# A change to a kernel

A Trainium2 kernel in Tile. Each change is traced through the code before it is run; then its result is given, and at the end why.

## The inputs

From the reference program:

~~~python
kernel_name = 'mk_adaln_ffn_d1_seqx_r4_f74301'
_drawn_inputs = setup_inputs
def setup_inputs(seed: int=0):
    np.random.seed(seed)
    _w = jnp.asarray
    def _rec_inputs():
        import jax
        import jax.numpy as jnp
        _rk = jax.random.key(seed)
        x = -1.394e-06 + 0.9999 * jax.random.normal(jax.random.fold_in(_rk, 1), (16, 256, 512), jnp.float32)
        _lenS = 256 - jax.random.randint(jax.random.fold_in(_rk, 7), (16,), 0, max(1, 256 // 4) + 1, jnp.int32)
        _lenS2 = 256 - jax.random.randint(jax.random.fold_in(_rk, 8), (16,), 0, max(1, 256 // 4) + 1, jnp.int32)
        cond_2048 = -0.00499425 + 1.0058 * jax.random.normal(jax.random.fold_in(_rk, 11), (16, 512), jnp.float32)
        return (x, cond_2048)
    x, cond_2048 = _rec_inputs()
    def _L0_cond_setup():
        import jax, jax.numpy as jnp
        import numpy as np
        B, T, D = (16, 128, 512)
        key = jax.random.key(seed)
        k0, k1, k2, k3 = jax.random.split(key, 4)
        scale = 1.0 / np.sqrt(D)
        return {'initial_state': jax.random.normal(k0, (B, D), jnp.float32), 'inputs': jax.random.normal(k1, (B, T, D), jnp.float32), 'W_ih': jax.random.normal(k2, (D, 3 * D), jnp.float32) * scale, 'W_hh': jax.random.normal(k3, (D, 3 * D), jnp.float32) * scale, 'b_ih': jnp.zeros((3 * D,), jnp.float32), 'b_hh': jnp.zeros((3 * D,), jnp.float32)}
    _L0_cond_all = _L0_cond_setup()
    _L0_cond_in = {k: v for k, v in _L0_cond_all.items() if k in ('W_ih', 'W_hh', 'b_ih', 'b_hh')}
    del _L0_cond_all
    def _L0_ffn_setup():
        import jax, jax.numpy as jnp
        import numpy as np
        IN_F, OUT_F = (512, 512)
        N_EXPERTS, RANK, TOP_K = (8, 128, 2)
        key = jax.random.key(seed)
        k_x, k_r, k_a, k_b = jax.random.split(key, 4)
        hidden_states = jax.random.normal(k_x, (4, 1024, IN_F), dtype=jnp.float32)
        router_w = jax.random.normal(k_r, (IN_F, N_EXPERTS), dtype=jnp.float32) * IN_F ** (-0.5)
        Wa = jax.random.normal(k_a, (N_EXPERTS, IN_F, RANK), dtype=jnp.float32) * IN_F ** (-0.5)
        Wb = jax.random.normal(k_b, (N_EXPERTS, RANK, OUT_F), dtype=jnp.float32) * RANK ** (-0.5)
        return {'hidden_states': hidden_states, 'router_w': router_w, 'Wa': Wa, 'Wb': Wb}
    _L0_ffn_all = _L0_ffn_setup()
    _L0_ffn_in = {k: v for k, v in _L0_ffn_all.items() if k in ('router_w', 'Wa', 'Wb')}
    del _L0_ffn_all
    return {'x': x, 'cond_2048': cond_2048, 'L0_cond_W_ih': _L0_cond_in['W_ih'], 'L0_cond_W_hh': _L0_cond_in['W_hh'], 'L0_cond_b_ih': _L0_cond_in['b_ih'], 'L0_cond_b_hh': _L0_cond_in['b_hh'], 'L0_ffn_router_w': _L0_ffn_in['router_w'], 'L0_ffn_Wa': _L0_ffn_in['Wa'], 'L0_ffn_Wb': _L0_ffn_in['Wb']}
def setup_inputs(seed=0):
    import zlib
    import numpy as np
    out = dict(_drawn_inputs(seed))
    spreads = {'L0_cond_b_ih': (0.0, 0.1), 'L0_cond_b_hh': (0.0, 0.1)}
    factors = {}
    for name, (base, spread) in spreads.items():
        noise = np.random.default_rng([zlib.crc32(name.encode()), seed]).standard_normal(out[name].shape)
        drawn = base * np.exp(spread * noise) if base else spread * noise
        out[name] = jnp.asarray(drawn.astype(out[name].dtype))
    for name, factor in factors.items():
        out[name] = (out[name] * factor).astype(out[name].dtype)
    return out
~~~

## The kernel

This version passes the check below.

~~~python
from contextlib import ExitStack
import concourse.bass as bass
import concourse.tile as tile
from concourse import mybir
from concourse.masks import make_identity, make_upper_triangular
from concourse._compat import with_exitstack
FP = mybir.dt.float32
I32 = mybir.dt.int32
ORDER = mybir.DependencyInfo(
    mybir.DependencyClass.NoSync, mybir.DependencyReason.DATA
)
SYNC = mybir.DependencyInfo(
    mybir.DependencyClass.Sync, mybir.DependencyReason.DATA
)
AF = mybir.ActivationFunctionType
ALU = mybir.AluOpType
AX = mybir.AxisListType
PSUM = bass.MemoryType.PSUM
P = 128
TS = 8
CHUNKS = [7, 11, 7, 4]
U = 64
LAG = 10
EARLY = list(range(82, 128, 4))
ROOM = {
    "ps": 3, "xg": 4, "wa": 3, "wb": 3, "xt": 2, "at": 2, "yg": 2, "xr": 3, "a": 1, "aT": 1,
    "hc": 1, "load": 2, "copy": 2, "turn": 2, "early": 2,
}
def keep_order(tc):
    last = {}
    for ins in list(tc.nc.cur_bb.bb.instructions):
        if ins.engine in last:
            tc.add_manual_dep(ins, last[ins.engine], ORDER, reason="order")
        last[ins.engine] = ins.name
@with_exitstack
def gru_moe_kernel(
    ctx: ExitStack,
    tc: tile.TileContext,
    x: bass.AP,
    cond: bass.AP,
    w_ih: bass.AP,
    w_hh: bass.AP,
    b_ih: bass.AP,
    b_hh: bass.AP,
    router_w: bass.AP,
    wa: bass.AP,
    wb: bass.AP,
    out: bass.AP,
):
    nc = tc.nc
    pe, dve, act, pool, sp = nc.tensor, nc.vector, nc.scalar, nc.gpsimd, nc.sync
    B, T, D = x.shape
    E, _, R = wa.shape
    NJ = D // P
    NQ = P // 32
    NB = T // TS
    NM = TS // 2
    G = 3 * D
    HE = E // 2
    NU = P // U
    def n_units(k):
        return (2 * P * k + (U - 1) * E) // U
    def slabs_of(k):
        return (n_units(k) + NU - 1) // NU
    const = ctx.enter_context(tc.tile_pool(name="const", bufs=1))
    xp = ctx.enter_context(tc.tile_pool(name="xp", bufs=2))
    xtp = ctx.enter_context(tc.tile_pool(name="xtp", bufs=3))
    stp = ctx.enter_context(tc.tile_pool(name="stp", bufs=3))
    rwp = ctx.enter_context(tc.tile_pool(name="rwp", bufs=2))
    chk = ctx.enter_context(tc.tile_pool(name="chk", bufs=2))
    slb = ctx.enter_context(tc.tile_pool(name="slb", bufs=4))
    dram = ctx.enter_context(
        tc.tile_pool(name="dram", bufs=2, space=bass.MemoryType.DRAM)
    )
    dramc = ctx.enter_context(
        tc.tile_pool(name="dramc", bufs=1, space=bass.MemoryType.DRAM)
    )
    moe = ctx.enter_context(tc.tile_pool(name="moe", bufs=2))
    ps_g = ctx.enter_context(tc.tile_pool(name="ps_g", bufs=1, space=PSUM))
    ps_b = ctx.enter_context(tc.tile_pool(name="ps_b", bufs=3, space=PSUM))
    ps_r = ctx.enter_context(tc.tile_pool(name="ps_r", bufs=1, space=PSUM))
    def big(name):
        return ps_b.tile([P, 512], FP, tag="big", name=name)
    xs = {}
    def load_x(i):
        xt = xp.tile([P, NM, P], FP, tag="x", name=f"x_{i}")
        for j in range(NJ):
            for s in range(2):
                p0 = 32 * j + 16 * s
                sp.dma_start(
                    xt[p0 : p0 + B],
                    x[:, i * TS + s : (i + 1) * TS : 2, j * P : (j + 1) * P],
                )
        xs[i] = xt
    load_x(0)
    h0 = const.tile([P, P], FP, name="h0")
    dve.memset(h0, 0.0)
    for j in range(NJ):
        act.dma_start(
            h0[32 * j + 16 : 32 * j + 32, :], cond[:, j * P : (j + 1) * P]
        )
    b_rows = {}
    for side, src in enumerate((b_ih, b_hh)):
        for g in (0, 2, 1):
            tag = ("xg", "wbg")[side]
            b_rows[side, g] = slb.tile(
                [1, D], FP, tag=tag, bufs=(4, 3)[side], name=f"b_{side}_{g}"
            )
            act.dma_start(b_rows[side, g], src[None, g * D : (g + 1) * D])
    def load_w(name, src):
        w = const.tile([P, NQ, G], FP, name=name)
        for q in range(NQ):
            for j in range(NJ):
                d0 = j * P + q * 32
                sp.dma_start(w[32 * j : 32 * j + 32, q, :], src[d0 : d0 + 32, :])
        return w
    wih = load_w("wih", w_ih)
    whh = load_w("whh", w_hh)
    load_x(1)
    wr_sb = const.tile([P, NQ, E], FP, name="wr_sb")
    wa_sb = const.tile([P, NQ, E, R], FP, name="wa_sb")
    wb_sb = const.tile([P, E, D], FP, name="wb_sb")
    zero = const.tile([P, 512], FP, name="zero")
    pool.memset(zero, 0.0)
    ones = const.tile([P, 1], FP, name="ones")
    pool.memset(ones, 1.0)
    half = const.tile([P, 1], FP, name="half")
    pool.memset(half, 0.5)
    ident = const.tile([P, P], FP, name="ident")
    make_identity(nc, ident)
    upper = const.tile([P, P], FP, name="upper")
    make_upper_triangular(nc, upper, val=1.0, diag=False)
    ones_sq = const.tile([P, P], FP, name="ones_sq")
    pool.memset(ones_sq, 1.0)
    KM = max(CHUNKS)
    SM = max(slabs_of(k) for k in CHUNKS)
    UM = NU * SM
    pages = const.tile([P, NU * KM], FP, name="pages")
    for k in range(NU * KM):
        pool.memset(pages[:, k : k + 1], float(U * k))
    count = const.tile([P, UM], FP, name="count")
    for k in range(UM):
        pool.memset(count[:, k : k + 1], float(k))
    before = const.tile([P, E, E], FP, name="before")
    pool.memset(before, 0.0)
    for e in range(1, E):
        pool.memset(before[:, e, 0:e], 1.0)
    x_slots = [
        dramc.tile([SM * P, D], FP, name=f"x_slots_{n}") for n in range(2)
    ]
    x_users = [[], []]
    n_slots = [max(slabs_of(k) for k in CHUNKS[n::2]) for n in range(2)]
    def clear(n, k):
        ins = sp.dma_start(x_slots[n][k * P : (k + 1) * P, :], zero).ins
        x_users[n].append(ins.name)
    hists = []
    for n in range(3):
        hist = const.tile([P, TS, NQ, 48], FP, name=f"hist_{n}")
        pool.memset(hist, 0.0)
        hists.append(hist)
    rt = ps_r.tile([P, 512], FP, name="rt")
    pe.matmul(rt, lhsT=zero[:, 0:P], rhs=zero, start=True, stop=True)
    banks = []
    for n in range(2):
        pair = []
        for what in ("rn", "z"):
            g = ps_g.tile([P, 512], FP, name=f"{what}_{n}")
            for j in range(NJ):
                pe.matmul(
                    g[32 * j : 32 * j + 32, :], lhsT=zero[:, 0:32], rhs=zero,
                    start=True, stop=True,
                )
            pair.append(g)
        banks.append(pair)
    bias = const.tile([P, 4, P], FP, name="bias")
    bias_ps = big("bias_ps")
    for n, parts in enumerate((((0, 0), (1, 0)), ((1, 2),), ((0, 2),), ((0, 1), (1, 1)))):
        for k, (side, g) in enumerate(parts):
            for j in range(NJ):
                pe.matmul(
                    bias_ps[32 * j : 32 * j + 32, n * P : (n + 1) * P],
                    lhsT=ones_sq[0:1, 0:32],
                    rhs=b_rows[side, g][:, j * P : (j + 1) * P],
                    start=(k == 0), stop=(k == len(parts) - 1),
                )
    act.copy(bias.rearrange("p g d -> p (g d)"), bias_ps)
    xts = {}
    early = {}
    seeds = []
    def seed(m):
        if m < T // 2:
            src = early.pop(m) if m in EARLY else bias
            for n, b in enumerate((src[:, 0:3, :], src[:, 3:4, :])):
                b = b.rearrange("p g d -> p (g d)")
                ins = act.copy(banks[m % 2][n][:, 0 : b.shape[1]], b).ins
                if seeds:
                    tc.add_manual_dep(ins, seeds[-1].name, SYNC, reason="seen")
                seeds.append(ins)
    def trans_x(m):
        if m < T // 2 and m not in EARLY:
            xt = xtp.tile([P, NQ, 32], FP, tag="xT", name=f"xT_{m}")
            dve.transpose(
                xt.rearrange("p q c -> p (q c)"), xs[m // NM][:, m % NM, :]
            )
            xts[m] = xt
    def gate_in(m, q, seen=None):
        if m in EARLY:
            return
        w = wih[:, q, :].rearrange("p (g j d) -> p g j d", g=3, j=NJ)
        rn, zb = banks[m % 2]
        for j in range(NJ):
            pe.matmul(
                rn[32 * j : 32 * j + 32, 0 : 3 * P].rearrange(
                    "p (g d) -> p g d", g=3
                )[:, 0:3:2, :],
                lhsT=xts[m][:, q, :], rhs=w[:, 0:3:2, j, :],
                start=False, stop=(q == NQ - 1), skip_group_check=True,
            )
        for j in range(NJ):
            ins = pe.matmul(
                zb[32 * j : 32 * j + 32, 0:P],
                lhsT=xts[m][:, q, :], rhs=w[:, 1, j, :],
                start=False, stop=(q == NQ - 1), skip_group_check=True,
            ).ins
            if seen is not None and j == 0:
                tc.add_manual_dep(ins, seen.name, SYNC, reason="seen")
    def softmax(i, lg, nrm):
        rn = moe.tile([P, 1], FP, tag="rn", name=f"rn_{i}")
        dve.tensor_scalar_max(rn, nrm, 2e-12)
        dve.reciprocal(rn, rn)
        ls = moe.tile([P, E], FP, tag="ls", name=f"ls_{i}")
        dve.tensor_scalar_mul(ls, lg[:, 0:E], rn)
        mx = moe.tile([P, 1], FP, tag="mx", name=f"mx_{i}")
        dve.reduce_max(mx, ls, axis=AX.X)
        dve.tensor_scalar_mul(mx, mx, -1.0)
        ex = moe.tile([P, E], FP, tag="ex", name=f"ex_{i}")
        sm = moe.tile([P, 1], FP, tag="sm", name=f"sm_{i}")
        act.activation(ex, ls, AF.Exp, bias=mx, accum_out=sm)
        return ex, sm
    def top2(i, ex, sm, mask, cb):
        pr = moe.tile([P, 14], FP, tag="pr", name=f"pr_{i}")
        pool.memset(pr[:, E:14], 2.0)
        rs = moe.tile([P, 1], FP, tag="rs", name=f"rs_{i}")
        dve.reciprocal(rs, sm)
        dve.tensor_scalar_mul(pr[:, 0:E], ex, rs)
        m8 = moe.tile([P, 8], FP, tag="m8", name=f"m8_{i}")
        dve.max(m8, pr)
        rp = moe.tile([P, 14], FP, tag="rp", name=f"rp_{i}")
        dve.match_replace(rp, m8, pr, -1.0)
        s2 = moe.tile([P, 1], FP, tag="s2", name=f"s2_{i}")
        dve.tensor_scalar(s2, m8[:, 6:7], m8[:, 7:8], 2.0, ALU.add, ALU.mult)
        dve.reciprocal(s2, s2)
        dve.tensor_scalar(mask, rp[:, 0:E], 0.0, None, ALU.is_lt)
        dve.scalar_tensor_tensor(cb, pr[:, 0:E], s2, mask, ALU.mult, ALU.mult)
    class Piece:
        def __init__(self, gap=1, cost=0.0, pe=(), then=(), takes="", gives=""):
            self.gap, self.cost = gap, cost
            self.pe, self.then = list(pe), list(then)
            self.takes, self.gives = takes.split(), gives.split()
    def tokens(h, q, c):
        b0 = 16 + 4 * c
        return h[:, :, q, b0 : b0 + 4].rearrange("p t b -> p b t")
    def router(h):
        for q in range(NQ):
            for c in range(NJ):
                pe.matmul(
                    rt[32 * c : 32 * c + E, 0:32].rearrange("p (b t) -> p b t", t=TS),
                    lhsT=wr_sb[:, q, :], rhs=tokens(h, q, c),
                    start=(q == 0), stop=(q == NQ - 1),
                )
    class Early:
        def __init__(self, m):
            self.m, self.x = m, None
        def load(self):
            m = self.m
            if self.x is not None:
                return
            self.x = slb.tile([P, D], FP, tag="yg1", bufs=2, name=f"xe_{m}")
            for j in range(NJ):
                for s in range(2):
                    p0 = 32 * j + 16 * s
                    sp.dma_start(
                        self.x[p0 : p0 + B, 0:P],
                        x[:, 2 * m + s, j * P : (j + 1) * P],
                    )
        def turn(self):
            self.xt = slb.tile([P, NQ, 32], FP, tag="at", bufs=2, name=f"xTe_{self.m}")
            dve.transpose(self.xt.rearrange("p q c -> p (q c)"), self.x[:, 0:P])
        def into(self, what, q):
            if what == "rn" and q == 0:
                self.ps = big(f"gi_{self.m}").rearrange("p (g d) -> p g d", g=4)
            w = wih[:, q, :].rearrange("p (g j d) -> p g j d", g=3, j=NJ)
            for j in range(NJ):
                g = self.ps[32 * j : 32 * j + 32]
                if what == "rn":
                    pe.matmul(
                        g[:, 0:3:2, :], lhsT=self.xt[:, q, :], rhs=w[:, 0:3:2, j, :],
                        start=(q == 0), stop=(q == NQ - 1),
                    )
                else:
                    pe.matmul(
                        g[:, 3, :], lhsT=self.xt[:, q, :], rhs=w[:, 1, j, :],
                        start=(q == 0), stop=(q == NQ - 1),
                    )
        def keep(self):
            gi = slb.tile([P, 4, P], FP, tag="yg0", bufs=2, name=f"ge_{self.m}")
            act.copy(gi[:, 0, :], self.ps[:, 0, :])
            act.copy(gi[:, 2:4, :], self.ps[:, 2:4, :])
            pool.tensor_copy(gi[:, 1, :], bias[:, 1, :])
            pool.tensor_add(gi[:, 0, :], gi[:, 0, :], bias[:, 0, :])
            pool.tensor_add(gi[:, 2:4, :], gi[:, 2:4, :], bias[:, 2:4, :])
            self.gi = gi
        def store(self):
            self.dram = dramc.tile([P, 4, P], FP, name=f"gd_{self.m}")
            sp.dma_start(self.dram, self.gi)
            at_step(2 * self.m - 16, self.back)
        def back(self):
            early[self.m] = moe.tile([P, 4, P], FP, tag="gl", name=f"gl_{self.m}")
            sp.dma_start(early[self.m], self.dram)
        def plan(self):
            pieces = [
                Piece(then=[("load",)], takes="early"),
                Piece(gap=2, then=[("turn",)], takes="at"),
            ] + [
                Piece(gap=0, cost=c, pe=[("into", what, q)])
                for what, c in (("rn", 0.43), ("z", 0.22))
                for q in range(NQ)
            ] + [Piece(then=[("store",)], gives="early")]
            pieces[2].gap, pieces[2].takes = 1, ["ps"]
            pieces[9].then, pieces[9].gives = [("keep",)], ["ps", "at"]
            return pieces
    earlies = [Early(m) for m in EARLY]
    for a in earlies[0:2]:
        a.load()
    for j in range(NJ):
        sp.dma_start(
            wr_sb[32 * j : 32 * j + 32, :, :],
            router_w[j * P : (j + 1) * P, :].rearrange("(q c) e -> c q e", c=32),
        )
        for q in range(NQ):
            d0 = j * P + q * 32
            sp.dma_start(
                wa_sb[32 * j : 32 * j + 32, q, :, :],
                wa[:, d0 : d0 + 32, :].rearrange("e c r -> c e r"),
            )
    sp.dma_start(wb_sb, wb.rearrange("e r f -> r e f"))
    class Chunk:
        def __init__(self, c, k):
            self.c, self.k = c, k
            self.n_slabs = slabs_of(k)
            self.mask = chk.tile([P, KM + 1, E], FP, tag="mask", name=f"mask_{c}")
            self.pre = chk.tile([P, KM + 1, E], FP, tag="pre", name=f"pre_{c}")
            self.cb = chk.tile([P, KM, E], FP, tag="cb", name=f"cb_{c}")
            pool.memset(self.pre[:, 0, :], 0.0)
            pool.memset(self.mask[:, k, :], 0.0)
            self.x = x_slots[c % 2]
            self.y = dramc.tile([self.n_slabs * P, D], FP, name=f"y_slots_{c}")
            self.rows = []
            self.scatters, self.loads = [], []
        def ranks(self):
            c, k = self.c, self.k
            ps = rt
            n = k * E
            pe.matmul(
                ps[:, 0 : n + E], lhsT=ones_sq,
                rhs=self.pre[:, 0 : k + 1, :].rearrange("p k e -> p (k e)"),
                start=True, stop=False,
            )
            pe.matmul(
                ps[:, 0 : n + E], lhsT=upper,
                rhs=self.mask[:, 0 : k + 1, :].rearrange("p k e -> p (k e)"),
                start=False, stop=True,
            )
            self.rank = chk.tile([P, KM + 1, E], FP, tag="rank", name=f"rk_{c}")
            dve.tensor_copy(
                self.rank[:, 0 : k + 1, :].rearrange("p k e -> p (k e)"),
                ps[:, 0 : n + E],
            )
        def places(self):
            c, k = self.c, self.k
            n = NU * k
            full = chk.tile([P, E, NU * KM], FP, tag="full", bufs=1, name=f"full_{c}")
            dve.tensor_tensor(
                full[:, :, 0:n],
                self.rank[:, k, :, None].broadcast_to([P, E, n]),
                pages[:, None, 0:n].broadcast_to([P, E, n]),
                ALU.is_gt,
            )
            t8 = chk.tile([P, E], FP, tag="t8", name=f"t8_{c}")
            dve.reduce_sum(t8, full[:, :, 0:n], axis=AX.X)
            self.t8 = t8
        def places2(self):
            c, k, t8 = self.c, self.k, self.t8
            tri = chk.tile([P, E, E], FP, tag="tri", name=f"tri_{c}")
            dve.tensor_tensor(
                tri, before, t8[:, None, :].broadcast_to([P, E, E]), ALU.mult
            )
            first = chk.tile([P, E], FP, tag="first", name=f"first_{c}")
            dve.reduce_sum(first, tri, axis=AX.X)
            slot = chk.tile([P, KM, E], FP, tag="slot", name=f"slot_{c}")
            sv = slot[:, 0:k, :]
            dve.scalar_tensor_tensor(
                sv, first[:, None, :].broadcast_to([P, k, E]), float(U),
                self.rank[:, 0:k, :], ALU.mult, ALU.add,
            )
            dve.scalar_tensor_tensor(
                sv, sv, 1.0, self.mask[:, 0:k, :], ALU.add, ALU.mult
            )
            self.first, self.sv = first, sv
        def places3(self):
            c, k, sv = self.c, self.k, self.sv
            self.hi = chk.tile([P, KM], FP, tag="hi", name=f"hi_{c}")
            dve.reduce_max(self.hi[:, 0:k], sv, axis=AX.X)
            lo = chk.tile([P, KM], FP, tag="lo", name=f"lo_{c}")
            dve.reduce_sum(lo[:, 0:k], sv, axis=AX.X)
            dve.tensor_sub(lo[:, 0:k], lo[:, 0:k], self.hi[:, 0:k])
            self.idx = []
            for v, what in ((self.hi, "ihi"), (lo, "ilo")):
                ix = chk.tile([P, KM], I32, tag=what, bufs=3, name=f"{what}_{c}")
                dve.tensor_scalar(
                    ix[:, 0:k], v[:, 0:k], -1.0, 0.0, ALU.add, ALU.max
                )
                self.idx.append(ix)
        def experts(self):
            c, S = self.c, NU * self.n_slabs
            end = chk.tile([P, E], FP, tag="end", name=f"end_{c}")
            dve.tensor_add(end, self.first, self.t8)
            past = chk.tile([P, UM, E - 1], FP, tag="past", bufs=1, name=f"past_{c}")
            dve.tensor_tensor(
                past[:, 0:S, :],
                end[:, None, 0 : E - 1].broadcast_to([P, S, E - 1]),
                count[:, 0:S, None].broadcast_to([P, S, E - 1]),
                ALU.is_le,
            )
            ef = chk.tile([P, UM], FP, tag="ef", name=f"ef_{c}")
            dve.reduce_sum(ef[:, 0:S], past[:, 0:S, :], axis=AX.X)
            self.expert = chk.tile([P, UM], I32, tag="expert", name=f"expert_{c}")
            dve.tensor_copy(self.expert[:, 0:S], ef[:, 0:S])
        def weights(self):
            c, k = self.c, self.k
            eq = chk.tile([P, KM, E], FP, tag="eq", name=f"eq_{c}")
            dve.tensor_tensor(
                eq[:, 0:k, :], self.sv,
                self.hi[:, 0:k, None].broadcast_to([P, k, E]), ALU.is_equal,
            )
            dve.tensor_mul(eq[:, 0:k, :], eq[:, 0:k, :], self.cb[:, 0:k, :])
            whi = chk.tile([P, KM], FP, tag="whi", bufs=3, name=f"whi_{c}")
            dve.reduce_sum(whi[:, 0:k], eq[:, 0:k, :], axis=AX.X)
            wlo = chk.tile([P, KM], FP, tag="wlo", bufs=3, name=f"wlo_{c}")
            dve.reduce_sum(wlo[:, 0:k], self.cb[:, 0:k, :], axis=AX.X)
            dve.tensor_sub(wlo[:, 0:k], wlo[:, 0:k], whi[:, 0:k])
            self.w = [whi, wlo]
        def fetch(self, k):
            ht = moe.tile([P, D], FP, tag="ht2", bufs=2, name=f"ht2_{self.c}_{k}")
            sp.dma_start(ht, self.rows[k].rearrange("b t d -> (b t) d"))
            self.ht = getattr(self, "ht", {})
            self.ht[k] = ht
        def scatter(self, k):
            for ix in self.idx:
                ins = pool.indirect_dma_start(
                    out=self.x[:, :],
                    out_offset=bass.IndirectOffsetOnAxis(ap=ix[:, k : k + 1], axis=0),
                    in_=self.ht[k][:, :],
                    in_offset=None,
                    bounds_check=SM * P - 1,
                    oob_is_err=False,
                ).ins
                key = f"scatter_{self.c}"
                if self.scatters:
                    tc.declare_no_dep(ins, group=key, reason="different slots")
                tc.add_to_no_dep_group(key, ins)
                for name in x_users[self.c % 2]:
                    tc.add_manual_dep(ins, name, SYNC, reason="slots")
                self.scatters.append(ins.name)
        def plan(self):
            k = self.k
            pieces = [
                Piece(gap=7, cost=0.9, pe=[("ranks",)],
                      then=[("places",), ("places2",)]),
                Piece(then=[("places3",)]),
                Piece(then=[("experts",)]),
                Piece(then=[("weights",)]),
            ] + [Piece() for _ in range(k - 2)]
            pieces[0].then[:0] = [("fetch", m) for m in range(2)]
            for m in range(k):
                pieces[2 + m].then.append(("scatter", m))
                if m + 2 < k:
                    pieces[2 + m].then.append(("fetch", m + 2))
            return pieces
    class Route:
        def __init__(self, i, hist, rows, chunk, k):
            self.i, self.hist, self.rows = i, hist, rows
            self.chunk, self.k = chunk, k
        def keep(self):
            hd = dram.tile([B, TS, D], FP, tag="H", bufs=14, name=f"H_{self.i}")
            for j in range(NJ):
                for s in range(2):
                    p0 = 32 * j + 16 * s
                    sp.dma_start(
                        hd[:, s:TS:2, j * P : (j + 1) * P],
                        self.rows[p0 : p0 + B, s:TS:2, :],
                    )
            self.chunk.rows.append(hd)
        def fetch(self):
            self.ht = moe.tile([P, D], FP, tag="ht", name=f"ht_{self.i}")
            sp.dma_start(
                self.ht, self.chunk.rows[self.k].rearrange("b t d -> (b t) d")
            )
        def logits(self):
            router(self.hist)
        def soft0(self):
            self.lg = moe.tile([P, 32], FP, tag="lgs", name=f"lg_{self.i}")
            dve.transpose(self.lg, rt[:, 0:32])
        def norm(self):
            i = self.i
            ss = moe.tile([P, 1], FP, tag="ss", name=f"ss_{i}")
            act.activation(self.ht, self.ht, AF.Square, accum_out=ss)
            self.nrm = moe.tile([P, 1], FP, tag="nrm", name=f"nrm_{i}")
            pool.tensor_tensor(self.nrm, ss, half, ALU.pow)
        def soft1(self):
            self.ex, self.sm = softmax(self.i, self.lg, self.nrm)
        def soft2(self):
            ch, k = self.chunk, self.k
            top2(self.i, self.ex, self.sm, ch.mask[:, k, :], ch.cb[:, k, :])
            pool.tensor_add(ch.pre[:, k + 1, :], ch.pre[:, k, :], ch.mask[:, k, :])
        def plan(self):
            return [
                Piece(then=[("keep",)]),
                Piece(cost=0.35, pe=[("logits",)], then=[("fetch",), ("soft0",)]),
                Piece(gap=2, then=[("norm",)]),
                Piece(then=[("soft1",)]),
                Piece(then=[("soft2",)]),
            ]
    class Slab:
        def __init__(self, chunk, n):
            self.chunk, self.n = chunk, n
            self.name = f"{chunk.c}_{n}"
        def load(self):
            n, ch = self.n, self.chunk
            self.xg = slb.tile([P, P // 32, P], FP, tag="xg", name=f"xg_{self.name}")
            for j in range(NJ):
                ins = sp.dma_start(
                    self.xg[32 * j : 32 * j + 32],
                    ch.x[n * P : (n + 1) * P, j * P : (j + 1) * P].rearrange(
                        "(g s) d -> s g d", s=32
                    ),
                ).ins
                for name in ch.scatters:
                    tc.add_manual_dep(ins, name, SYNC, reason="slots")
                ch.loads.append(ins.name)
            if n == ch.n_slabs - 1:
                x_users[ch.c % 2] = ch.loads
        def expert(self, u):
            k = NU * self.n + u
            return pool.value_load(
                self.chunk.expert[0:1, k : k + 1], min_val=0, max_val=E - 1
            )
        def weights_a(self):
            self.wa = slb.tile(
                [P, NU, NQ, R], FP, tag="wag", bufs=3, name=f"wag_{self.name}"
            )
            for u in range(NU):
                e = self.expert(u)
                pool.tensor_copy(
                    self.wa[:, u, :, :],
                    wa_sb[:, :, bass.ds(e, 1), :].rearrange("p q e r -> p (q e) r"),
                )
        def weights_b(self):
            self.wb = slb.tile([P, NU, D], FP, tag="wbg", bufs=3, name=f"wbg_{self.name}")
            for u in range(NU):
                e = self.expert(u)
                pool.tensor_copy(
                    self.wb[:, u, :],
                    wb_sb[:, bass.ds(e, 1), :].rearrange("p e f -> p (e f)"),
                )
        def turn(self):
            self.xt = slb.tile([P, NQ, P], FP, tag="xgT", bufs=2, name=f"xgT_{self.name}")
            dve.transpose(
                self.xt.rearrange("p q (g s) -> p g q s", s=32),
                self.xg.rearrange("p g (q c) -> p g q c", c=32),
            )
        def down(self, u):
            if u == 0:
                self.ps = big(f"at_ps_{self.name}")
            us = slice(U * u, U * u + U)
            for q in range(NQ):
                for c in range(NJ):
                    c32 = slice(32 * c, 32 * c + 32)
                    pe.matmul(
                        self.ps[c32, us], lhsT=self.wa[:, u, q, c32],
                        rhs=self.xt[:, q, us], start=(q == 0), stop=(q == NQ - 1),
                    )
        def mid(self):
            self.at = slb.tile([P, P], FP, tag="at", bufs=2, name=f"at_{self.name}")
            act.copy(self.at, self.ps[:, 0:P])
        def up(self, n):
            if n == 0:
                self.ps = big(f"y_ps_{self.name}")
            half = slice(n * (D // 2), (n + 1) * (D // 2))
            for c in range(NJ):
                c32 = slice(32 * c, 32 * c + 32)
                pe.matmul(
                    self.ps[c32, half], lhsT=self.at[:, c32],
                    rhs=self.wb[:, 32 * c // U, half],
                    start=True, stop=True,
                )
        def store(self):
            n = self.n
            y = slb.tile([P, D], FP, tag="y", bufs=2, name=f"y_{self.name}")
            act.copy(y, self.ps)
            sp.dma_start(self.chunk.y[n * P : (n + 1) * P, :], y)
        def plan(self):
            return [
                Piece(then=[("load",)], takes="xg load", gives="load"),
                Piece(gap=2, then=[("weights_a",)], takes="wa copy", gives="copy"),
                Piece(then=[("weights_b",)], takes="wb copy", gives="copy"),
                Piece(then=[("turn",)], takes="xt turn", gives="xg turn"),
                Piece(cost=0.45, pe=[("down", 0)], takes="ps"),
                Piece(gap=0, cost=0.45, pe=[("down", 1)], then=[("mid",)],
                      takes="at", gives="ps xt wa"),
                Piece(cost=0.43, pe=[("up", 0)], takes="ps"),
                Piece(gap=0, cost=0.43, pe=[("up", 1)], then=[("store",)],
                      gives="ps wb at"),
            ]
    class Combine:
        def __init__(self, i, chunk, k):
            self.i, self.chunk, self.k = i, chunk, k
        def load(self):
            i, ch = self.i, self.chunk
            self.xr = moe.tile([P, D], FP, tag="xr", bufs=3, name=f"xr_{i}")
            sp.dma_start(self.xr, x[:, i * TS : (i + 1) * TS, :])
            self.y = []
            for n, ix in enumerate(ch.idx):
                y = slb.tile([P, D], FP, tag=f"yg{n}", bufs=2, name=f"yg_{i}_{n}")
                pool.indirect_dma_start(
                    out=y[:, :],
                    out_offset=None,
                    in_=ch.y[:, :],
                    in_offset=bass.IndirectOffsetOnAxis(
                        ap=ix[:, self.k : self.k + 1], axis=0
                    ),
                    bounds_check=ch.n_slabs * P - 1,
                    oob_is_err=False,
                )
                self.y.append(y)
        def add(self, n):
            i, k, o = self.i, self.k, self.xr
            dve.scalar_tensor_tensor(
                o, self.y[n], self.chunk.w[n][:, k : k + 1], o, ALU.mult, ALU.add
            )
            if n:
                sp.dma_start(out[:, i * TS : (i + 1) * TS, :], o)
        def plan(self):
            return [
                Piece(then=[("load",)], takes="xr yg"),
                Piece(gap=3, then=[("add", 0)], takes="turn", gives="turn"),
                Piece(then=[("add", 1)], takes="turn", gives="turn xr yg"),
            ]
    class Moe:
        def __init__(self, i, hist):
            self.i, self.hist = i, hist
            self.ps = {}
        def prep(self):
            i = self.i
            self.hc = moe.tile([P, NQ, P], FP, tag="hc", bufs=1, name=f"hc_{i}")
            for q in range(NQ):
                pool.tensor_copy(
                    self.hc[:, q, :].rearrange("p (b t) -> p b t", t=TS),
                    self.hist[:, :, q, 16:32].rearrange("p t b -> p b t"),
                )
            self.sq = moe.tile([P, NQ, P], FP, tag="ht", name=f"sq_{i}")
            pool.tensor_mul(self.sq, self.hc, self.hc)
        def load(self):
            i = self.i
            self.xr = moe.tile([P, D], FP, tag="xr", bufs=3, name=f"xr_{i}")
            sp.dma_start(self.xr, x[:, i * TS : (i + 1) * TS, :])
        def route(self):
            router(self.hist)
            for q in range(NQ):
                for c in range(NJ):
                    pe.matmul(
                        rt[32 * c : 32 * c + 1, 32:64],
                        lhsT=ones, rhs=self.sq[:, q, 32 * c : 32 * c + 32],
                        start=(q == 0), stop=(q == NQ - 1),
                    )
        def soft1(self):
            i = self.i
            self.lg = moe.tile([P, 2, 32], FP, tag="lg", name=f"lg_{i}")
            dve.transpose(self.lg.rearrange("p n e -> p (n e)"), rt[:, 0:64])
            self.nrm = moe.tile([P, 1], FP, tag="nrm", name=f"nrm_{i}")
            pool.tensor_tensor(self.nrm, self.lg[:, 1, 0:1], half, ALU.pow)
        def soft2(self):
            self.ex, self.sm = softmax(self.i, self.lg[:, 0, :], self.nrm)
        def soft3(self):
            i = self.i
            mask = moe.tile([P, E], FP, tag="mask", name=f"mask_b{i}")
            self.cb = moe.tile([P, E], FP, tag="cb", name=f"cb_b{i}")
            top2(i, self.ex, self.sm, mask, self.cb)
            self.a, self.aT = {}, {}
        def down(self, s, q):
            if q == 0:
                self.ps["a", s] = big(f"a_ps_{self.i}_{s}")
            for c in range(NJ):
                c32 = slice(32 * c, 32 * c + 32)
                pe.matmul(
                    self.ps["a", s][c32, :],
                    lhsT=self.hc[:, q, c32],
                    rhs=wa_sb[:, q, s * HE : (s + 1) * HE, :].rearrange(
                        "p e r -> p (e r)"
                    ),
                    start=(q == 0),
                    stop=(q == NQ - 1),
                )
        def scale(self, s):
            e4 = slice(s * HE, (s + 1) * HE)
            self.a[s] = moe.tile([P, HE, R], FP, tag="ht", name=f"a_{self.i}_{s}")
            dve.tensor_mul(
                self.a[s],
                self.ps.pop(("a", s)).rearrange("p (e r) -> p e r", e=HE),
                self.cb[:, e4, None].broadcast_to([P, HE, R]),
            )
        def trans(self, s):
            ps = big(f"aT_ps_{self.i}_{s}")
            for k in range(HE):
                pe.transpose(
                    ps[:, k * P : (k + 1) * P], self.a[s][:, k, :], ident
                )
            self.ps["t", s] = ps
        def evict(self, s):
            self.aT[s] = moe.tile([P, HE, P], FP, tag="ht2", name=f"aT_{self.i}_{s}")
            act.copy(
                self.aT[s].rearrange("p e t -> p (e t)"),
                self.ps.pop(("t", s)),
            )
        def up(self, e):
            if e == 0:
                self.ps["o"] = big(f"o_ps_{self.i}")
            for c in range(NJ):
                c32 = slice(32 * c, 32 * c + 32)
                pe.matmul(
                    self.ps["o"][c32, :],
                    lhsT=self.aT[e // HE][:, e % HE, c32],
                    rhs=wb_sb[:, e, :],
                    start=(e == 0),
                    stop=(e == E - 1),
                )
        def store(self):
            i = self.i
            dve.tensor_add(self.xr, self.ps.pop("o"), self.xr)
            sp.dma_start(out[:, i * TS : (i + 1) * TS, :], self.xr)
        def plan(self):
            pieces = [
                Piece(then=[("prep",)], takes="hc a"),
                Piece(cost=0.6, pe=[("route",)], then=[("soft1",)], gives="a"),
                Piece(cost=0.86, pe=[("down", 0, 0)], then=[("soft2",)], takes="ps"),
                Piece(cost=0.86, pe=[("down", 0, 1)], then=[("soft3",)], takes="a"),
                Piece(gap=0, cost=0.86, pe=[("down", 0, 2)]),
                Piece(gap=0, cost=0.86, pe=[("down", 0, 3)], then=[("scale", 0)],
                      gives="ps"),
            ] + [Piece(gap=0, cost=0.86, pe=[("down", 1, q)]) for q in range(NQ)] + [
                Piece(cost=0.6, pe=[("trans", 0)], then=[("evict", 0)],
                      takes="ps aT", gives="ps"),
                Piece(cost=0.6, pe=[("trans", 1)], then=[("evict", 1)],
                      takes="ps", gives="ps a hc"),
            ] + [Piece(gap=0, cost=0.86, pe=[("up", e)]) for e in range(E)]
            pieces[6].takes = ["ps"]
            pieces[9].then, pieces[9].gives = [("scale", 1)], ["ps"]
            pieces[12].gap, pieces[12].takes = 1, ["ps"]
            pieces[14].then, pieces[14].takes = [("load",)], ["xr"]
            pieces[19].then, pieces[19].gives = [("store",)], "ps aT xr".split()
            return pieces
    def h_in(hist, t):
        return hist[:, t, :, 0:32] if t % 2 == 0 else hist[:, t, :, 16:48]
    def step(i, t, hT, hrow, rows, first=None):
        rn, zb = banks[(i * NM + t // 2) % 2]
        def new(what, bufs=3):
            return stp.tile([P, P], FP, tag=what, bufs=bufs, name=f"{what}_{i}_{t}")
        def w(q, j):
            return whh[:, q, :].rearrange("p (g j d) -> p g j d", g=3, j=NJ)[:, :, j, :]
        def into_rn(q):
            for j in range(NJ):
                pe.matmul(
                    rn[32 * j : 32 * j + 32, 0 : 2 * P].rearrange(
                        "p (g d) -> p g d", g=2
                    ),
                    lhsT=hT[:, q, :], rhs=w(q, j)[:, 0:3:2, :],
                    start=False, stop=(q == NQ - 1), skip_group_check=True,
                )
        def into_z(q):
            for j in range(NJ):
                pe.matmul(
                    zb[32 * j : 32 * j + 32, 0:P],
                    lhsT=hT[:, q, :], rhs=w(q, j)[:, 1, :],
                    start=False, stop=(q == NQ - 1), skip_group_check=True,
                )
        if first is not None:
            for q in range(NQ):
                first(q)
                into_rn(q)
                into_z(q)
        else:
            for q in range(NQ):
                into_rn(q)
        r = new("r", 4)
        act.activation(r, rn[:, 0:P], AF.Tanh, scale=0.5)
        if first is None:
            for q in range(NQ):
                into_z(q)
        z = new("z", 4)
        seen = act.activation(z, zb[:, 0:P], AF.Tanh, scale=0.5).ins
        n = new("n")
        dve.scalar_tensor_tensor(n, r, 1.0, rn[:, P : 2 * P], ALU.add, ALU.mult)
        dve.scalar_tensor_tensor(n, n, 0.5, rn[:, 2 * P : 3 * P], ALU.mult, ALU.add)
        act.activation(n, n, AF.Tanh)
        zh = new("zh", 2)
        dve.scalar_tensor_tensor(zh, z, 1.0, hrow, ALU.add, ALU.mult)
        m = new("m", 2)
        dve.scalar_tensor_tensor(m, z, 1.0, n, ALU.subtract, ALU.mult)
        hn = rows[:, t, :]
        dve.scalar_tensor_tensor(hn, zh, 0.5, m, ALU.mult, ALU.subtract)
        hist = hists[i % 3]
        lo = 16 if t % 2 == 0 else 0
        dve.transpose(
            hist[:, t, :, lo : lo + 32], hn.rearrange("p (q c) -> p q c", q=NQ)
        )
        return h_in(hist, t), seen
    def back(hT, name):
        hrow = stp.tile([P, P], FP, tag="h", name=name)
        dve.transpose(hrow.rearrange("p (q c) -> p q c", q=NQ), hT)
        return hrow
    dve.tensor_scalar_mul(h0, h0, 2.0)
    h0T = const.tile([P, NQ, 48], FP, name="h0T")
    pool.memset(h0T, 0.0)
    dve.transpose(h0T[:, :, 0:32], h0.rearrange("p (q c) -> p q c", q=NQ))
    hT = h0T[:, :, 16:48]
    hrow = back(hT, "h_first")
    trans_x(0)
    trans_x(1)
    seed(0)
    seed(1)
    for m, q in [(0, q) for q in range(NQ)] + [(1, q) for q in range(NQ - 1)]:
        gate_in(m, q)
    def arrive(q):
        cut = 2 * D
        dve.tensor_scalar_mul(whh[:, q, 0:cut], whh[:, q, 0:cut], 0.5)
        act.mul(whh[:, q, cut:G], whh[:, q, cut:G], 0.5)
        if q:
            idle = big(f"idle_{q}")
            for _ in range(2):
                for j in range(NJ):
                    pe.matmul(
                        idle[32 * j : 32 * j + 32, :], lhsT=zero[:, 0:32], rhs=zero,
                        start=True, stop=True,
                    )
    agents = []
    starts = {}
    room = dict(ROOM)
    ends = [TS * sum(CHUNKS[: c + 1]) for c in range(len(CHUNKS))]
    ready = [e + LAG + k for e, k in zip(ends, CHUNKS)]
    n_slabs = [slabs_of(k) for k in CHUNKS]
    def at_step(n, make):
        starts.setdefault(n, []).append(make)
    def begin(agent, rank, by=None):
        agent.place, agent.by = rank, by
        agent.todo = agent.plan()
        agent.since = now
        agents.append(agent)
        agents.sort(key=lambda a: a.place)
    chunks = []
    def slabs(c):
        ch = chunks[c]
        by = ready[c + 1] + 5 if c + 1 < len(CHUNKS) else T + 2
        ch.left = n_slabs[c]
        for n in range(n_slabs[c]):
            begin(Slab(ch, n), 1 + c, by)
    def combines(ch):
        k0 = ends[ch.c] // TS - ch.k
        for n in range(ch.k):
            at_step(
                now + 1 + n * (3 if now < T - TS else 1),
                lambda n=n: begin(Combine(k0 + n, ch, n), 8),
            )
    for c, k in enumerate(CHUNKS):
        at_step(ends[c] - k * TS, lambda c=c, k=k: chunks.append(Chunk(c, k)))
        at_step(ready[c], lambda c=c: slabs(c))
    at_step(2, lambda: [begin(a, 20) for a in earlies])
    for n in range(2):
        for k in range(n_slots[n]):
            at_step(6 + k + n * n_slots[0], lambda n=n, k=k: clear(n, k))
    credit = 0.0
    def choose(spare):
        nonlocal credit
        rates = {}
        for a in agents:
            if a.by is not None:
                rates[a.by] = rates.get(a.by, 0.0) + sum(p.cost for p in a.todo)
        credit += sum(r / max(1, by - now) for by, r in rates.items())
        credit = min(credit, 1.3) if now <= T else 3.5
        spent = 0.0
        picked = []
        stuck = set()
        for a in agents:
            gap = now - a.since
            while a.todo and a.todo[0].gap <= gap:
                p = a.todo[0]
                key = (a.place, len(a.todo)) if a.place else None
                if key in stuck or any(room[x] < 1 for x in p.takes):
                    break
                if p.cost and a.by is not None:
                    if spent + p.cost > spare and credit < 0.5 * p.cost:
                        break
                    credit -= p.cost
                if isinstance(a, Early) and spent + p.cost > spare:
                    break
                spent += p.cost
                for x in p.takes:
                    room[x] -= 1
                picked.append((a, p))
                a.todo.pop(0)
                a.since = now
                gap = 0
            if a.todo and a.place:
                stuck.add((a.place, len(a.todo)))
        return picked
    def advance(phase, picked):
        for a, p in picked:
            for what, *args in (p.then if phase else p.pe):
                getattr(a, what)(*args)
            if phase:
                for x in p.gives:
                    room[x] += 1
        if phase:
            for a in [a for a in agents if not a.todo]:
                agents.remove(a)
                if isinstance(a, Slab):
                    a.chunk.left -= 1
                    if not a.chunk.left:
                        combines(a.chunk)
    def new_rows(i):
        rows = rwp.tile([P, TS, P], FP, tag="rows", name=f"rows_{i}")
        dve.memset(rows[0:1, 0, 0:1], 0.0)
        return rows
    n_sparse = sum(CHUNKS)
    now = 0
    rows_next = new_rows(0)
    for i in range(NB):
        rows, rows_next = rows_next, None
        for t in range(TS):
            for make in starts.pop(now, []):
                make()
            now += 1
            m = i * NM + t // 2
            hT, seen = step(i, t, hT, hrow, rows, arrive if now == 1 else None)
            if m == 0:
                if t == 0:
                    gate_in(1, NQ - 1, seen)
            elif m + 1 < T // 2:
                q = 0 if t % 2 == 0 else 2
                gate_in(m + 1, q)
                gate_in(m + 1, q + 1, seen)
            picked = choose(1.8 if m + 1 in EARLY else 0.5)
            advance(0, picked)
            hrow = back(hT, f"h_{i}_{t}")
            advance(1, picked)
            if t % 2 == 0:
                trans_x(m + 2)
            else:
                seed(m + 2)
            if t == 3 and i + 2 < NB:
                load_x(i + 2)
            if t == TS - 2:
                rows_next = new_rows(i + 1)
        if i < n_sparse:
            ch = chunks[-1]
            k = i - (ends[ch.c] // TS - ch.k)
            begin(Route(i, hists[i % 3], rows, ch, k), 0)
            if k == ch.k - 1:
                begin(ch, 0)
        else:
            begin(Moe(i, hists[i % 3]), 10 + i, T + 4)
    while agents or starts:
        for make in starts.pop(now, []):
            make()
        now += 1
        picked = choose(0.0)
        advance(0, picked)
        advance(1, picked)
    keep_order(tc)
_INS = [
    "x",
    "cond_2048",
    "L0_cond_W_ih",
    "L0_cond_W_hh",
    "L0_cond_b_ih",
    "L0_cond_b_hh",
    "L0_ffn_router_w",
    "L0_ffn_Wa",
    "L0_ffn_Wb",
]
_OUTS = [((16, 256, 512), "float32")]
def kernel(**inputs):
    import numpy as _np
    import concourse.bacc as _bacc
    import concourse.tile as _tile
    from concourse import mybir as _mybir
    from concourse.bass_utils import run_bass_kernel_spmd as _run
    nc = _bacc.Bacc("TRN2", target_bir_lowering=False, num_devices=1)
    arrays, args = {}, []
    for name in _INS:
        a = _np.ascontiguousarray(inputs[name])
        arrays[f"in_{name}_dram"] = a
        args.append(
            nc.dram_tensor(
                f"in_{name}_dram", a.shape, _mybir.dt.from_np(a.dtype), kind="ExternalInput"
            ).ap()
        )
    for i, (shape, dtype) in enumerate(_OUTS):
        dt = _mybir.dt.from_np(_np.dtype(dtype))
        args.append(nc.dram_tensor(f"out_{i}_dram", shape, dt, kind="ExternalOutput").ap())
    with _tile.TileContext(nc) as tc:
        gru_moe_kernel(tc, *args)
    r = _run(nc, [arrays], core_ids=[0])
    got = tuple(r.results[0][f"out_{i}_dram"] for i in range(len(_OUTS)))
    return got[0]
~~~

## The check

Each version is built for the chip and then run in the instruction-level simulator with its race detector on. The run must end, and the outputs must be finite and agree with the reference within bounds. A version can fail by a data race, a semaphore race, a deadlock, NaN or inf, wrong values, a read of memory that it has not written, or a refusal by the build. The simulator fills memory that was never written with NaN and refuses most reads of bytes that still belong to an earlier tile. Tile gives a tile its slot at its first write; tiles of one tag take their slots in the order in which the code first writes them, while other ready work may be reordered; a deadlock over slots is found when the kernel is built.

## Change 1, to the kernel above

~~~diff
--- before.py
+++ after.py
@@ -18,10 +18,10 @@
 PSUM = bass.MemoryType.PSUM
 P = 128
 TS = 8
-CHUNKS = [7, 11, 7, 4]
+CHUNKS = [6, 9, 7, 4, 3]
 U = 64
 LAG = 10
-EARLY = list(range(82, 128, 4))
+EARLY = list(range(104, 128, 2))
 ROOM = {
     "ps": 3, "xg": 4, "wa": 3, "wb": 3, "xt": 2, "at": 2, "yg": 2, "xr": 3, "a": 1, "aT": 1,
     "hc": 1, "load": 2, "copy": 2, "turn": 2, "early": 2,
@@ -313,7 +313,7 @@
         def store(self):
             self.dram = dramc.tile([P, 4, P], FP, name=f"gd_{self.m}")
             sp.dma_start(self.dram, self.gi)
-            at_step(2 * self.m - 16, self.back)
+            at_step(2 * self.m - 10, self.back)
         def back(self):
             early[self.m] = moe.tile([P, 4, P], FP, tag="gl", name=f"gl_{self.m}")
             sp.dma_start(early[self.m], self.dram)
@@ -416,7 +416,7 @@
             dve.tensor_sub(lo[:, 0:k], lo[:, 0:k], self.hi[:, 0:k])
             self.idx = []
             for v, what in ((self.hi, "ihi"), (lo, "ilo")):
-                ix = chk.tile([P, KM], I32, tag=what, bufs=3, name=f"{what}_{c}")
+                ix = chk.tile([P, KM], I32, tag=what, bufs=4, name=f"{what}_{c}")
                 dve.tensor_scalar(
                     ix[:, 0:k], v[:, 0:k], -1.0, 0.0, ALU.add, ALU.max
                 )
@@ -444,9 +444,9 @@
                 self.hi[:, 0:k, None].broadcast_to([P, k, E]), ALU.is_equal,
             )
             dve.tensor_mul(eq[:, 0:k, :], eq[:, 0:k, :], self.cb[:, 0:k, :])
-            whi = chk.tile([P, KM], FP, tag="whi", bufs=3, name=f"whi_{c}")
+            whi = chk.tile([P, KM], FP, tag="whi", bufs=4, name=f"whi_{c}")
             dve.reduce_sum(whi[:, 0:k], eq[:, 0:k, :], axis=AX.X)
-            wlo = chk.tile([P, KM], FP, tag="wlo", bufs=3, name=f"wlo_{c}")
+            wlo = chk.tile([P, KM], FP, tag="wlo", bufs=4, name=f"wlo_{c}")
             dve.reduce_sum(wlo[:, 0:k], self.cb[:, 0:k, :], axis=AX.X)
             dve.tensor_sub(wlo[:, 0:k], wlo[:, 0:k], whi[:, 0:k])
             self.w = [whi, wlo]
~~~

### Trace

1. The diff, in order.
 - `CHUNKS` becomes [6, 9, 7, 4, 3]. This drives KM, SM, UM, `x_slots`, `ends`, `ready` and every `chk` tile width that uses KM or UM.
 - `EARLY` becomes 104..126 step 2. It touches tags yg1, at, yg0 and gl, and the DRAM tiles `gd_*`.
 - `back` is scheduled at 2m-10 instead of 2m-16 (tag gl, two slots).
 - ihi and ilo go to bufs=4.
 - whi and wlo go to bufs=4.

2. Sums. 6+9+7+4+3 = 29 and 7+11+7+4 = 29, so `n_sparse` and the three Moe blocks stay. `ends` = 48, 120, 176, 208, 232; `ready` = 64, 139, 193, 222, 245. With `n_units` = (256k+504)//64, the units are 31, 43, 35, 23, 19 and the slabs 16, 22, 18, 12, 10. SM falls from 26 to 22 and KM from 11 to 9. In `ranks` the matmul width is at most 72+8 = 80 columns, inside one 512-column bank.

3. Space. pages, count, past, full and the other KM tiles shrink. The four added slots are 36 bytes of data each per partition. Growth is small, so no sum is needed.

4. Is every `x_slots` row written before a load? `n_slots` = [max(16,18,10), max(22,12)] = [18, 22]. Clears fall on steps 6..23 and 24..45. The first scatter of chunk 0 follows step 48+8. Loads read n_slabs*128 rows, within the cleared rows. Rows left from two chunks earlier are finite.

5. Does k=3 break `Chunk.plan`? There are 4+(3-2) = 5 pieces. Scatters sit at pieces 2, 3 and 4; fetches 0 and 1 at piece 0, fetch 2 at piece 2. The last scatter is at e+8+k and slabs begin at e+10+k, so `ch.scatters` is full at the first load. The last route's `soft2` is at e+6, and `ranks` has `gap=7`.

6. Do two-slot `chk` tags survive five chunks? mask and pre of chunk 4 are written at step 208, while chunk 2 finishes its weights near 186. Tag expert is read by slabs: expert_2 comes near 185 with chunk 0 due by 144; expert_3 near 217 with chunk 1 due by 198; expert_4 near 241 with chunk 2 due by 227. The value loads precede the slab matmuls, so releases come first on that plan.

7. `x_users[c % 2] = ch.loads` must be set before the scatters of chunk c+2. Chunk 4 scatters from about 241, after chunk 2's loads due before 227. Chunk 3 scatters from about 217, after chunk 1's.

8. ihi, ilo, whi and wlo: with four slots only chunk 4 reuses, taking chunk 0's. Chunk 0's combines start after its slabs, near 145, and end about 18 steps on. Chunk 4 writes near 240. The slot is free.

9. gl: `back` at 2m-10, the reader `early.pop(m)` in `seed` at step 2m-3. Pair 104: write 198, read 205. Pair 106: 202, 209. Pair 108: 206, after 205, so the third tile finds its release already emitted. Last: 242, 249. Two slots suffice; the old 2m-16 would have put four in flight at a spacing of four steps.

10. EARLY holds even m only. Odd m keep `trans_x` and `gate_in`, and `load_x` still runs for all blocks. Two earlies in a row never fall on adjacent pairs, so banks and `seed` alternate as written. `xts[m]` is never read for an early m, since `gate_in` returns.

11. Does each `store` precede its 2m-10? If not, `early.pop` has no entry. Earlies start at step 2 and need four steps of 0.43 plus two of 2*0.22, about six steps each. Routes steal a step per eight. That gives eight or nine done before slabs compete near 69. The rest have deadlines from 230 to 242. Slabs rank first and use 0.45 of the 0.5 spare; the gap before step 144, and `1.8` on half the steps from 206, must hold about three more. The first deadline moved from 148 to 198, which eases the front. Exact planner output cannot be formed by hand here.

12. Earlies left late share yg0 and yg1 with Combine, and tag at with slabs. Each Combine is three steps apart, with `add` 0 releasing yg0 at its fourth step; one Combine plus one `ge` fits two slots. For yg1, an unturned `xe` beside two combines makes the pool wait for `add` 1, one step later. No certain cycle was found, though a starved early holding at remains possible.

13. Weighing: no certain fault. The main risk is a slot cycle or late `store` from planning. The riskiest new access is the gl reuse, closed by `at_step(2 * self.m - 10, self.back)`. The forecast is a pass.

Verdict before the run: it passes the check (chance of passing: 70 in 100).

### Result

The version passed the check. It also gave the right result on a Trainium2 chip.

## Why change 1 passed

A near version deadlocked:

~~~text
DeadlockException: Deadlock detected!
Tile gl_108_20263 (needed by I-20264, InstDMACopy from kernel.py::320) is waiting for a slot of tag 'gl' of pool 'moe' (bufs=2); all of that tag's slots are held by gl_104_19298, gl_106_19762.
If the tiles on a line above must be live at the same time, raise bufs= for their tag or give some of them another tag.
  line 1022, in kernel: with _tile.TileContext(nc) as tc:
~~~

From that version to this one:

~~~diff
--- before.py
+++ after.py
@@ -19,5 +19,4 @@
 P = 128
 TS = 8
-LOG = []
 CHUNKS = [6, 9, 7, 4, 3]
 U = 64
@@ -315,5 +314,5 @@
             self.dram = dramc.tile([P, 4, P], FP, name=f"gd_{self.m}")
             sp.dma_start(self.dram, self.gi)
-            at_step(2 * self.m - 16, self.back)
+            at_step(2 * self.m - 10, self.back)
         def back(self):
             early[self.m] = moe.tile([P, 4, P], FP, tag="gl", name=f"gl_{self.m}")
@@ -418,5 +417,5 @@
             self.idx = []
             for v, what in ((self.hi, "ihi"), (lo, "ilo")):
-                ix = chk.tile([P, KM], I32, tag=what, bufs=3, name=f"{what}_{c}")
+                ix = chk.tile([P, KM], I32, tag=what, bufs=4, name=f"{what}_{c}")
                 dve.tensor_scalar(
                     ix[:, 0:k], v[:, 0:k], -1.0, 0.0, ALU.add, ALU.max
@@ -446,7 +445,7 @@
             )
             dve.tensor_mul(eq[:, 0:k, :], eq[:, 0:k, :], self.cb[:, 0:k, :])
-            whi = chk.tile([P, KM], FP, tag="whi", bufs=3, name=f"whi_{c}")
+            whi = chk.tile([P, KM], FP, tag="whi", bufs=4, name=f"whi_{c}")
             dve.reduce_sum(whi[:, 0:k], eq[:, 0:k, :], axis=AX.X)
-            wlo = chk.tile([P, KM], FP, tag="wlo", bufs=3, name=f"wlo_{c}")
+            wlo = chk.tile([P, KM], FP, tag="wlo", bufs=4, name=f"wlo_{c}")
             dve.reduce_sum(wlo[:, 0:k], self.cb[:, 0:k, :], axis=AX.X)
             dve.tensor_sub(wlo[:, 0:k], wlo[:, 0:k], whi[:, 0:k])
@@ -923,5 +922,4 @@
             if a.todo and a.place:
                 stuck.add((a.place, len(a.todo)))
-        LOG.append((now,spent,credit,[(type(a).__name__+str(getattr(a,'name',getattr(a,'i',''))),str(p.pe or '')+str(p.then or '')) for a,p in picked]))
         return picked
     def advance(phase, picked):
~~~

The weakest place is tag "gl" of pool `moe`, which holds two slots. `back` creates the tile and writes it by DMA, and `early.pop(m)` inside `seed(m)` starts the copies that read it last.

With `EARLY` spaced by two pairs, a new tile comes every four steps. `seed(m)` runs at the end of step 2m-3. With `at_step(2 * self.m - 10, self.back)`, pair 104 is written from step 198 and read in 205, 106 is written from 202, and 108 from 206, after the first reader. At most two are live.

The near version had `2 * self.m - 16`: writes at 192, 196 and 200, all before the read in 205. Its message names exactly that: gl_108 waits for a slot held by gl_104 and gl_106. The rule is in the message: a tile waits until a slot of its tag is free. `keep_order` ties each engine's instructions in code order, so later `sp` transfers stay behind the blocked one; likely the seed of 104 depends on some of them, but the message does not print that part of the cycle. The build found it, so that version never reached a chip.

The message does not show whether three slots for ihi, ilo, whi and wlo would also have failed; not run alone.

The trace in hindsight. Step 9 decided it: writes at 198, 202, 206 against reads at 205, 209 agree with the code, and a third live tile under `2m-16` matches the message. Step 12 has a false clause: "Each Combine is three steps apart". The code has `n * (3 if now < T - TS else 1)`, so sets scheduled from step 248 on, as chunk 4's must be with slabs starting at 245, are one step apart; the last `back`, at 242, is already past by then. Steps 11 and 12 left the planner's exact order as an estimate; the pass settles that each `store` came in time and that no slot cycle arose.

To carry over. When a change tightens the spacing of prefetched tiles, recount the tag's live tiles from first write to last read against bufs, with the real step of each write and read.
